# A change to a kernel

A Trainium2 kernel in Tile. Each change is traced through the code before it is run; then its result is given, and at the end why.

## The inputs

From the reference program:

~~~python
kernel_name = 'mk_conv_attn_hybrid_d2_conv_nchw256_b1f00c'
~~~

The reference program's inputs, by name, type and shape:

~~~text
x: float32 [4, 256, 64, 64]
L0_conv_w_in: float32 [256, 256]
L0_conv_w_out: float32 [256, 256]
L0_conv_w_gate: float32 [256, 256]
L0_conv_b_gate: float32 [256]
L0_conv_ln_g: float32 [256]
L0_conv_ln_b: float32 [256]
L0_conv_m_in_w: float32 [1024, 256]
L0_conv_m_conv_w: float32 [512, 4]
L0_conv_m_conv_b: float32 [512]
L0_conv_m_xproj_w: float32 [48, 512]
L0_conv_m_dt_w: float32 [512, 16]
L0_conv_m_dt_b: float32 [512]
L0_conv_m_Alog: float32 [512, 16]
L0_conv_m_D: float32 [512]
L0_conv_m_out_w: float32 [256, 512]
L1_attn_W_in: float32 [1160, 256]
L1_attn_conv_w: float32 [640, 4]
L1_attn_conv_b: float32 [640]
L1_attn_dt_bias: float32 [8]
L1_attn_A_log: float32 [8]
L1_attn_Dp: float32 [8]
L1_attn_gnorm_w: float32 [512]
L1_attn_norm_w: float32 [256]
L1_attn_W_out: float32 [256, 512]
L1_ffn_gate_w: float32 [256, 8]
L1_ffn_gate_b: float32 [8]
L1_ffn_w1: float32 [8, 256, 1024]
L1_ffn_b1: float32 [8, 1024]
L1_ffn_w2: float32 [8, 1024, 256]
L1_ffn_b2: float32 [8, 256]
~~~

## The kernel

This version passes the check below. Parts that the changes do not touch are left out, as marked.

~~~python
from contextlib import ExitStack
import concourse.bass as bass
import concourse.tile as tile
from concourse import mybir
from concourse.masks import make_identity
from concourse._compat import with_exitstack
F32 = mybir.dt.float32
U32 = mybir.dt.uint32
AF = mybir.ActivationFunctionType
ALU = mybir.AluOpType
AX = mybir.AxisListType
PSUM = bass.MemoryType.PSUM
DRAM = bass.MemoryType.DRAM
P = 128
T = 256
Q = 128
NS = T // Q
C = 256
DI = 512
KC = C // P
KD = DI // P
NST = 16
SQ = 4
R = P // SQ
NG = DI // R
DTR = 16
NH = 8
HD = 64
N2 = 64
TAPS = 4
DTK = 32
# ... lines 32 to 34 left out
ROW = C + 1
@with_exitstack
def tile_conv_attn_hybrid(ctx: ExitStack, tc: tile.TileContext, a: dict, out: bass.AP, cap: int, st: int):
    nc = tc.nc
    mm = nc.tensor.matmul
    act = nc.scalar.activation
    tt = nc.vector.tensor_tensor
    ts = nc.vector.tensor_scalar
    x = a["x"]
    NB, _, L = x.shape
    NCH = L // T
# ... lines 46 to 48 left out
    def nm(s):
        return f"{s}_{next(names)}"
    const = ctx.enter_context(tc.tile_pool(name="const", bufs=1))
# ... lines 52 to 55 left out
    ident = const.tile([P, P], F32, name="ident")
# ... lines 57 to 62 left out
    one_c = column(1.0)
    eps5_c = column(1e-5)
    EPS = 1.1920928955078125e-07
    epsb_c = column(EPS * 1e-5)
    def mixers(es):
        wp = es.enter_context(tc.tile_pool(name="weights", bufs=1))
        dram2 = es.enter_context(tc.tile_pool(name="dram2", bufs=3, space=DRAM))
        wk = es.enter_context(tc.tile_pool(name="work", bufs=1))
        pw = es.enter_context(tc.tile_pool(name="pw", bufs=1, space=PSUM))
        pu = es.enter_context(tc.tile_pool(name="pu", bufs=1, space=PSUM))
        py_p = es.enter_context(tc.tile_pool(name="py", bufs=1, space=PSUM))
# ... lines 74 to 78 left out
        def work(shape, tag, bufs=1):
            return wk.tile(shape, F32, name=nm(tag), tag=tag, bufs=bufs)
        def bank_a():
            return pw.tile([P, 512], F32, name=nm("bank_a"), tag="a", bufs=2)
        def bank_b():
            return pw.tile([P, 512], F32, name=nm("bank_b"), tag="b", bufs=1)
        def bank_c():
            return pw.tile([P, 512], F32, name=nm("bank_c"), tag="c", bufs=2)
# ... lines 87 to 99 left out
        m_cb = load("m_conv_b")
# ... lines 101 to 103 left out
        neg_a0 = load("m_Alog")
# ... lines 105 to 109 left out
        s_in = load("W_in", nc.scalar)
        s_cw = load("conv_w", nc.scalar)
        s_cb = load("conv_b", nc.scalar)
# ... lines 113 to 132 left out
        mean_c = filled(1.0 / C, [P, P], "mean_c")
        mean_d = filled(1.0 / DI, [P, P], "mean_d")
        ones = filled(1.0, [P, P], "ones")
# ... lines 136 to 142 left out
        before = mask("before", -1, -1, 1)
        after = mask("after", -1, 1, -1)
        def diagonal(scales, name):
            rows, n = scales.shape
# ... lines 147 to 150 left out
        diag_d0 = diagonal(m_d, "diag_d0")
        diag_d1 = diagonal(s_d, "diag_d1")
        diag_bc = diagonal(s_cwbc, "diag_bc")
        sum4 = wp.tile([P, R], F32, name="sum4", tag="sum4")
# ... lines 155 to 162 left out
        taps_m = taps(m_cw, "taps_m")
        taps_x = taps(s_cw, "taps_x")
# ... lines 165 to 199 left out
        nc.scalar.copy(m_inb, pt_s[:, : 2 * KD])
        for k in range(KC):
            ts(m_in[:, k], m_in[:, k], ln_g[:, k : k + 1], None, ALU.mult)
        g_cen = g_w
        pt_s = bank_a()
        for k in range(KC):
            mm(pt_s[:, :NE], mean_c, g_w[:, k], start=k == 0, stop=k == KC - 1)
        for k in range(KC):
            tt(g_cen[:, k], g_w[:, k], pt_s[:, :NE], ALU.subtract)
# ... lines 209 to 222 left out
                nc.scalar.dma_start(
                    buf_d[r : r + P * k, :].rearrange("(p k) w -> p (k w)", p=P), zeros[:, : k * ROW]
                )
            nc.scalar.dma_start(ans_d[NSLOT : NSLOT + 1, :], zeros[0:1, :C])
        SETS = "natural_log_exp_and_others"
# ... lines 228 to 235 stand in the diff
        def mean_square(src, mean, sq, bank):
            nk = sq.shape[1]
            act(sq, src, AF.Square)
            pv = bank()
            for k in range(nk):
                mm(pv[:, :T], mean, sq[:, k], start=k == 0, stop=k == nk - 1)
            return pv[:, :T]
        def centred(src, tag, bank):
            pm = bank()
            for k in range(KC):
                mm(pm[:, :T], mean_c, src[:, k], start=k == 0, stop=k == KC - 1)
            xc = work([P, KC, T], f"xc{tag}")
            tt(xc, src, pm[:, None, :T].to_broadcast([P, KC, T]), ALU.subtract)
            return xc, mean_square(xc, mean_c, work([P, KC, T], "sq", 2), bank)
        def over_channels(t):
            return t[:, None, :].to_broadcast([P, KC, T])
        def halo(raw, tag, first):
            if first:
                nc.gpsimd.memset(raw[:, :, : TAPS - 1], 0.0)
            else:
                nc.gpsimd.tensor_copy(raw[:, :, : TAPS - 1], carry[tag])
        def keep(raw, tag):
            tail = work([raw.shape[0], raw.shape[1], TAPS - 1], f"tail_{tag}", 2)
            nc.gpsimd.tensor_copy(tail, raw[:, :, T:])
            carry[tag] = tail
        def spread_rows(d):
# ... lines 262 to 268 stand in the diff
            for k in range(TAPS):
                nc.sync.dma_start(
                    t[k * R : (k + 1) * R], d[j * SQ : (j + 1) * SQ, :, k : k + T].rearrange("g c l -> c g l")
                )
            return t
        def convolve(raw4, weights, j, dst, bias, bank):
            pi = bank()[:, :T]
            for i in range(SQ):
                mm(pi[i * R : (i + 1) * R], weights[:, j * SQ + i], raw4[:, i], start=True, stop=True)
            act(dst, pi, AF.Identity, bias=bias[:, j : j + 1])
        def scratch(shape, tag):
# ... lines 280 to 309 stand in the diff
                    for m in range(2):
                        j = mp * 2 + m
# ... lines 312 to 388 stand in the diff
                for q in range(SQ):
# ... lines 390 to 507 stand in the diff
                    mm(po[:, m], w_res[:, k, m * P : (m + 1) * P], xin[:, k], start=k == 0, stop=False)
                for k in range(KC):
# ... lines 510 to 542 stand in the diff
                    o = DI + (mp * 2 + m) * P
# ... lines 544 to 552 stand in the diff
                for k in range(KC):
                    mm(
                        pd[:, s * NH : (s + 1) * NH],
                        xn[:, k, s * Q : (s + 1) * Q],
                        s_in[:, k, o : o + NH],
                        start=k == 0,
                        stop=k == KC - 1,
# ... lines 560 to 625 stand in the diff
                    mm(seg, after, cum[:, i * hh : (i + 1) * hh], start=True, stop=True)
                    act(decay[:, i * hh : (i + 1) * hh], seg.rearrange("p (h l) -> p h l", h=hh), AF.Exp)
                seg = bank_c()
                for g, hs in enumerate(halves):
# ... lines 630 to 647 stand in the diff
                xdt = work([P, NH, HD], "xdt")
                tt(
                    xdt,
                    px.rearrange("p (h d) -> p h d", h=NH),
# ... lines 652 to 658 stand in the diff
                for j in range(KD):
                    mm(po[:, j], diag_d1[:, j], xs[:, j, sl], start=j == 0, stop=False, skip_group_check=True)
                for h in range(NH):
                    mm(half(h), xdt[:, h], decay[:, h], start=False, stop=False, skip_group_check=True)
# ... lines 663 to 671 stand in the diff
                new = work([P, hh, HD], "state", 2)
# ... lines 673 to 686 stand in the diff
                    mm(po[:, m], s_out[:, k, m * P : (m + 1) * P], sz[:, k], start=k == 0, stop=k == KD - 1)
            t2 = work([P, KC, T], "t2")
# ... lines 689 to 695 stand in the diff
                    nc.tensor.transpose(pr[:, s, k * P : (k + 1) * P], t2[:, k, s * Q : (s + 1) * Q], ident)
            pl = bank_c()
            for s in range(NS):
                for k in range(KC):
                    mm(
                        pl[:, s * NE : (s + 1) * NE],
                        t2[:, k, s * Q : (s + 1) * Q],
                        g_cen[:, k],
                        start=k == 0,
                        stop=k == KC - 1,
                    )
            stats = work([P, NS, nc.vector.BN_STATS_DIM], "stats", 2)
            mv = work([P, NS, nc.vector.BN_AGGR_DIM], "mv", 2)
# ... lines 709 to 723 stand in the diff
                return t[:, :, None].to_broadcast([P, NS, NE])
            def along(t):
                return t[:, None].to_broadcast([P, NS, NE])
            ex = small("ex")
            tt(ex, pl[:, : NS * NE].rearrange("p (s e) -> p s e", s=NS), rstd.to_broadcast([P, NS, NE]), ALU.mult)
            tt(ex, ex, along(g_b), ALU.add)
            r = work([P, 6, NS], "red", 2)
            top, den, best, pos, slot, kept = (r[:, i] for i in range(6))
# ... lines 732 to 738 stand in the diff
            nc.vector.tensor_reduce(top, ex, AX.X, ALU.max)
            nc.vector.tensor_copy(row[:, :, C], top)
            hot = small("hot")
            tt(hot, ex, per(top), ALU.is_equal)
# ... lines 743 to 749 stand in the diff
                mm(o, before, hot[:, s], start=True, stop=False)
# ... lines 751 to 759 stand in the diff
            nc.vector.tensor_reduce(slot, hot, AX.X, ALU.add)
            ts(kept, pos, float(cap), None, ALU.is_lt)
            tt(slot, slot, pos, ALU.add)
            ts(slot, slot, float(-NSLOT), None, ALU.add)
            tt(slot, slot, kept, ALU.mult)
# ... lines 765 to 770 stand in the diff
                    out_offset=bass.IndirectOffsetOnAxis(ap=dest_all[:, i0 + s : i0 + s + 1], axis=0),
                    in_=row[:, s],
                    in_offset=None,
# ... lines 774 to 822 stand in the diff
        pt_p = es.enter_context(tc.tile_pool(name="pt", bufs=2, space=PSUM))
        ph_p = es.enter_context(tc.tile_pool(name="ph", bufs=4, space=PSUM))
        po_p = es.enter_context(tc.tile_pool(name="po", bufs=2, space=PSUM))
        cp = es.enter_context(tc.tile_pool(name="expert_const", bufs=1))
        one_row = cp.tile([1, P], F32, name="one_row")
# ... lines 828 to 831 left out
        for e in range(NE):
            w1 = wp.tile([P, KC, FF], F32, name=nm("w1"), tag="w1")
            nc.sync.dma_start(w1, a["w1"][e].rearrange("(k p) f -> p k f", p=P))
            w2 = wp.tile([P, KF, C], F32, name=nm("w2"), tag="w2")
            nc.sync.dma_start(w2, a["w2"][e].rearrange("(k p) d -> p k d", p=P))
            b1 = wp.tile([P, KF], F32, name=nm("b1"), tag="b1")
            nc.sync.dma_start(b1, a["b1"][e])
            b2 = wp.tile([1, C], F32, name=nm("b2"), tag="b2")
            nc.sync.dma_start(b2, a["b2"][e : e + 1])
            for r in range(e * cap, (e + 1) * cap, st):
                rows = wk.tile([P, nj, ROW], F32, name=nm("rows"), tag="rows", bufs=3)
                nc.sync.dma_start(rows, buf_d[r : r + st].rearrange("(j p) w -> p j w", p=P))
                xt = wk.tile([P, KC, st], F32, name=nm("xt"), tag="xt")
                for k in range(KC):
                    pt = pt_p.tile([P, st], F32, name=nm("pt"), tag="pt")
                    for j in range(nj):
                        nc.tensor.transpose(pt[:, j * P : (j + 1) * P], rows[:, j, k * P : (k + 1) * P], ident)
                    nc.vector.tensor_copy(xt[:, k], pt)
                hid = wk.tile([P, KF, st], F32, name=nm("hid"), tag="hid")
# ... lines 851 to 871 left out
                nc.vector.copy_predicated(fixed, ok, zero[:, None].to_broadcast([P, nj, C]))
                nc.scalar.dma_start(ans_d[r : r + st].rearrange("(j p) d -> p j d", p=P), fixed)
    def combine(es):
        wk = es.enter_context(tc.tile_pool(name="out_work", bufs=3))
        pt_p = es.enter_context(tc.tile_pool(name="out_ps", bufs=6, space=PSUM))
        W = 512
        nj = W // P
        for b in range(NB):
            for c in range(L // W):
                sl = slice(c * W, (c + 1) * W)
                t2 = wk.tile([P, KC, W], F32, name=nm("t2o"), tag="t2o")
                nc.sync.dma_start(t2, t2_d[b].rearrange("(k p) l -> p k l", p=P)[:, :, sl])
                rows = wk.tile([P, nj, C], F32, name=nm("ansrows"), tag="ansrows")
                for j in range(nj):
                    i = (b * L + c * W) // P + j
                    nc.gpsimd.indirect_dma_start(
                        out=rows[:, j],
# ... lines 889 to 892 left out
                for k in range(KC):
                    pt = pt_p.tile([P, W], F32, name=nm("pto"), tag="pto")
                    for j in range(nj):
                        nc.tensor.transpose(pt[:, j * P : (j + 1) * P], rows[:, j, k * P : (k + 1) * P], ident)
                    tt(t2[:, k], t2[:, k], pt, ALU.add)
# ... lines 898 to 903 stand in the diff
    def blocks(w):
        w = np.asarray(w)
        return w.reshape(-1, P, w.shape[1]).transpose(1, 0, 2)
    def cols(v):
        return np.asarray(v).reshape(-1, P).T
    def wide(w):
        pad = np.zeros((w.shape[0], DTK - DTR), w.dtype)
        return np.concatenate([w[:, :DTR], pad, w[:, DTR:]], axis=1)
    def by_tap(w):
        return np.asarray(w).reshape(NG, R, TAPS).transpose(2, 1, 0).reshape(P, NG)
# ... lines 914 to 916 left out
    at = {k[8:]: np.asarray(v) for k, v in i.items() if k.startswith("L1_attn_")}
# ... lines 918 to 955 left out
def kernel(**inputs):
# ... lines 957 to 960 left out
    nb, _, hh, ww = inputs["x"].shape
# ... lines 962 to 974 left out
~~~

## The check

Each version is built for the chip and then run in the instruction-level simulator with its race detector on. The run must end, and the outputs must be finite and agree with the reference within bounds. A version can fail by a data race, a semaphore race, a deadlock, NaN or inf, wrong values, a read of memory that it has not written, or a refusal by the build. The simulator fills memory that was never written with NaN and refuses most reads of bytes that still belong to an earlier tile. Tile gives a tile its slot at its first write; tiles of one tag take their slots in the order in which the code first writes them, while other ready work may be reordered; a deadlock over slots is found when the kernel is built. The race detector takes semaphore waits and drains, with what follows from them, as order. Queue order serves between TensorE's matmuls and transposes, except in the row-tile case below; on another engine it does not order a compute instruction's write after an earlier compute instruction's read, whatever the distance. It also counts as data races, when nothing orders them, two engines on one PSUM bank and 32-partition quadrant, reads included; two matmuls from different row tiles of one tiling mode into one bank and quadrant; and two Pool instructions in which different Q7 cores both read or both write the same 16 partitions, the cores being counted from each operand's start partition. A wait on an engine's compute instruction covers its earlier compute instructions. Most reads of SBUF or PSUM bytes last written under another tensor's name are refused, padding included.

## Change 1, to the kernel above

~~~diff
--- before.py
+++ after.py
@@ -228,8 +228,8 @@
         nc.scalar.preload_act_table_set(SETS)
         def silus(*tiles):
             for t in tiles:
-                tc.keep_in_program_order(act(t, t, AF.Silu))
-            return tc.keep_in_program_order(nc.scalar.preload_act_table_set(SETS))
+                act(t, t, AF.Silu)
+            nc.scalar.preload_act_table_set(SETS)
         def inv_sqrt(dst, src, eps, scale=1.0):
             act(dst, src, AF.Ln, bias=eps, scale=scale)
             act(dst, dst, AF.Exp, scale=-0.5)
@@ -262,7 +262,7 @@
             return d.rearrange("(j g) c l -> (g c) j l", j=KD)
         def to_taps(raw, tag):
             d = scratch([NG, R, TAPS - 1 + T], tag)
-            nc.sync.dma_start(spread_rows(d), raw)
+            nc.scalar.dma_start(spread_rows(d), raw)
             return d
         def tapped(d, j):
             t = work([P, SQ, T], "raw4", 3)
@@ -280,30 +280,38 @@
             return dram2.tile(shape, F32, name=nm(tag), tag=tag)
         carry = {}
         class Chunk:
-            pass
-        def front0(k_):
+            def __init__(self, b, c):
+                self.b, self.c = b, c
+                self.dt4, self.u4, self.gx, self.bc4, self.e0 = {}, {}, {}, {}, {}
+                self.da, self.h, self.p = {}, {}, {}
+        def front0(k_, at):
             first = k_.c == 0
             xin = load_x(k_, "xin")
-            yield
+            yield at + 1
             pc = two(bank_a())
             for m in range(KC):
                 for k in range(KC):
                     mm(pc[:, m], w_cen[:, k, m * P : (m + 1) * P], xin[:, k], start=k == 0, stop=k == KC - 1)
-            pv = mean_square(pc, mean_c, work([P, KC, T], "sq", 2), bank_a)
-            yield
-            rstd = work([P, T], "rstd", 3)
-            inv_sqrt(rstd, pv, eps5_c)
-            t = work([P, KC, T], "t")
-            tt(t, pc, over_channels(rstd), ALU.mult)
-            yield
+            sq = work([P, KC, T], "sq", 2)
+            act(sq, pc, AF.Square)
             k_.pre0 = pre0 = work([P, KC + 2 * KD, T], "pre0")
             pg = two(bank_a())
             for m in range(KC):
                 for k in range(KC):
                     mm(pg[:, m], w_gate[:, k, m * P : (m + 1) * P], xin[:, k], start=k == 0, stop=k == KC - 1)
+            for m in range(KC):
                 act(pre0[:, m], pg[:, m], AF.Identity, bias=b_gate[:, m : m + 1])
+            yield at + 2
+            pv = bank_a()
+            for k in range(KC):
+                mm(pv[:, :T], mean_c, sq[:, k], start=k == 0, stop=k == KC - 1)
+            rstd = work([P, T], "rstd", 3)
+            inv_sqrt(rstd, pv[:, :T], eps5_c)
+            t = work([P, KC, T], "t")
+            tt(t, pc, over_channels(rstd), ALU.mult)
             raw = work([P, KD, TAPS - 1 + T], "raw")
             halo(raw, "raw0", first)
+            yield at + 3
             for half in range(2):
                 for mp in range(2):
                     pi = two(bank_a())
@@ -312,77 +320,81 @@
                         o = half * KD + j
                         for k in range(KC):
                             mm(pi[:, m], m_in[:, k, o * P : (o + 1) * P], t[:, k], start=k == 0, stop=k == KC - 1)
+                    for m in range(2):
+                        j = mp * 2 + m
+                        o = half * KD + j
                         dst = raw[:, j, TAPS - 1 :] if half == 0 else pre0[:, KC + j]
                         act(dst, pi[:, m], AF.Identity, bias=m_inb[:, o : o + 1])
-                    yield
                 if half == 0:
                     keep(raw, "raw0")
                     d = to_taps(raw, "raw0_d")
-            parts = [tapped(d, 0)]
-            for j in range(KD):
-                if j + 1 < KD:
-                    parts.append(tapped(d, j + 1))
-                yield
+                    yield at + 4
+            yield at + 5
+            parts = [tapped(d, j) for j in range(2)]
+            yield at + 7
+            for j in range(2):
                 convolve(parts[j], taps_m, j, pre0[:, KC + KD + j], m_cb, bank_a)
-            yield
-        def mid0(k_, loaded):
+                parts.append(tapped(d, 2 + j))
+            yield at + 8
+            for j in range(2, KD):
+                convolve(parts[j], taps_m, j, pre0[:, KC + KD + j], m_cb, bank_a)
+        def mid0(k_):
             pre0 = k_.pre0
             xs = pre0[:, KC + KD :]
+            silus(pre0)
             k_.gx_d = scratch([2 * KD, P, T], "gx_d")
-            nc.sync.dma_start(k_.gx_d.rearrange("k p l -> p k l"), pre0[:, KC:])
+            nc.scalar.dma_start(k_.gx_d.rearrange("k p l -> p k l"), pre0[:, KC:])
+            yield 1
             rows = DTK + 2 * NST
             pd = bank_a()
             for k in range(KD):
                 mm(pd[:rows, :T], m_xp[:, k], xs[:, k], start=k == 0, stop=k == KD - 1)
+            z = pre0[:, :KC]
+            act(z, z, AF.Exp, scale=-1.0)
             dbl = work([rows, T], "dbl")
             act(dbl, pd[:rows, :T], AF.Identity, bias=dt_one)
             k_.bc_d = scratch([2, NST, T], "bc_d")
-            nc.sync.dma_start(k_.bc_d.rearrange("s n l -> (s n) l"), dbl[DTK:rows])
-            yield
+            nc.scalar.dma_start(k_.bc_d.rearrange("s n l -> (s n) l"), dbl[DTK:rows])
+            act(z, z, AF.Ln, bias=one_c)
+            act(z, z, AF.Exp, scale=-1.0)
+            k_.z_d = scratch([KC, P, T], "z_d")
+            nc.scalar.dma_start(k_.z_d.rearrange("k p l -> p k l"), z)
+            yield 2
             e = work([P, KD, T], "mid", 3)
             w = work([P, KD, T], "mid", 3)
             dt = work([P, KD, T], "mid", 3)
+            pps = []
             for mp in range(2):
                 pp = two(bank_a())
                 for m in range(2):
                     j = mp * 2 + m
                     mm(pp[:, m], m_dtw[:, j * P : (j + 1) * P], dbl[: DTR + 1], start=True, stop=True)
-                act(e[:, mp * 2 : mp * 2 + 2], pp, AF.Abs)
-                act(dt[:, mp * 2 : mp * 2 + 2], pp, AF.Relu)
+                pps.append(pp)
+            for mp in range(2):
+                act(e[:, mp * 2 : mp * 2 + 2], pps[mp], AF.Abs)
+                act(dt[:, mp * 2 : mp * 2 + 2], pps[mp], AF.Relu)
+            yield 3
             act(e, e, AF.Exp, scale=-1.0)
-            yield
-            z = pre0[:, :KC]
-            with tc.issue_after(loaded.ins):
-                act(z, z, AF.Exp, scale=-1.0)
-            act(z, z, AF.Ln, bias=one_c)
-            act(z, z, AF.Exp, scale=-1.0)
-            k_.z_d = scratch([KC, P, T], "z_d")
-            nc.sync.dma_start(k_.z_d.rearrange("k p l -> p k l"), z)
             act(w, e, AF.Identity, bias=one_c)
+            yield 4
             nc.vector.scalar_tensor_tensor(e, w, -1.0, e, ALU.add, ALU.subtract)
-            yield
+            yield 5
             act(w, w, AF.Ln)
             tt(dt, dt, e, ALU.subtract)
-            yield
+            yield 6
             tt(dt, dt, w, ALU.add)
             k_.dt_d = scratch([NG, R, T], "dt_d")
             nc.sync.dma_start(spread_rows(k_.dt_d), dt)
-            yield
+            yield 7
             tt(w, dt, xs, ALU.mult)
             k_.u_d = scratch([NG, R, T], "u_d")
             nc.sync.dma_start(spread_rows(k_.u_d), w)
-            yield
         da_bufs = []
         for i in range(2):
             t = wp.tile([P, SQ, T], F32, name=f"da{i}", tag=f"da{i}")
             nc.gpsimd.memset(t[:, :, 0:1], 0.0)
             da_bufs.append(t)
         turn = iter(range(10**9))
-        owed = []
-        def pay(ins=None):
-            for f in owed:
-                f(ins)
-            owed.clear()
         def load_j(k_, j):
             for name, src in (("dt4", k_.dt_d), ("u4", k_.u_d)):
                 t = work([P, SQ, T], name, 2)
@@ -390,118 +402,129 @@
                     nc.sync.dma_start(
                         t[q * R : (q + 1) * R], src[j * SQ : (j + 1) * SQ].rearrange("g c l -> c g l")
                     )
-                setattr(k_, name, {**getattr(k_, name, {}), j: t})
+                getattr(k_, name)[j] = t
+        def load_gx(k_, j):
+            k_.gx[j] = work([P, 2, T], "gx", 2)
+            nc.sync.dma_start(k_.gx[j], k_.gx_d.rearrange("(s j) p l -> j p s l", s=2)[j])
         def load_bc(k_, f):
-            t = work([P, 2, T], "bc4", SQ)
+            t = work([P, 2, T], "bc4", SQ + 1)
             for q in range(SQ):
                 for s in range(2):
                     nc.sync.dma_start(
                         t[q * R : (q + 1) * R, s], k_.bc_d[s, f * SQ + q, :].partition_broadcast(R)
                     )
-            return t
+            k_.bc4[f] = t
         def joins(k_, j):
-            e0 = work([P, SQ, SQ], "e0", 2)
+            if k_.c == 0:
+                return
+            k_.e0[j] = e0 = work([P, SQ, SQ], "e0", 2)
             sl = slice(j * SQ, (j + 1) * SQ)
             nc.gpsimd.tensor_tensor(
                 e0, neg_a0[:, sl], k_.dt4[j][:, :, 0:1].to_broadcast([P, SQ, SQ]), ALU.mult
             )
             act(e0, e0, AF.Exp)
-            nc.gpsimd.tensor_tensor(e0, e0, carry["h"][:, sl], ALU.mult)
-            return e0
-        def scan0(k_, after_it):
-            first = k_.c == 0
-            hlast = work([P, NG, SQ], "hlast", 2)
-            bcs = {}
-            e0 = None
-            def decays(u):
+            nc.gpsimd.tensor_tensor(e0, e0, k_.prev.hlast[:, sl], ALU.mult)
+        def decays(k_, u):
+            j, f = divmod(u, SQ)
+            k_.da[u] = da = da_bufs[next(turn) % len(da_bufs)]
+            for q in range(SQ):
+                act(da[:, q, 1:], k_.dt4[j][:, q, 1:], AF.Exp, scale=neg_a0[:, j * SQ + q, f : f + 1])
+        owed = []
+        def weigh(k_, u, beside):
+            j, f = divmod(u, SQ)
+            k_.p[u] = ps = []
+            for i in range(0, SQ, 2):
+                p = work([P, 2, T], "p", 4)
+                op = nc.gpsimd.tensor_tensor(
+                    p, k_.h[u][:, i : i + 2], k_.bc4[f][:, 1, None, :].to_broadcast([P, 2, T]), ALU.mult
+                )
+                ps += [p[:, 0], p[:, 1]]
+                if beside is not None and i == 0:
+                    tc.add_manual_dep(
+                        op.ins,
+                        beside.ins.name,
+                        mybir.DependencyInfo(mybir.DependencyClass.Sync, mybir.DependencyReason.DATA),
+                        reason="beside the next scan",
+                    )
+        def add_up(k_, u):
+            j, f = divmod(u, SQ)
+            if f == 0 and j % 2 == 0:
+                k_.py = py_p.tile([P, 2, T], F32, name=nm("py"), tag="py")
+            py = k_.py
+            if f == 0:
+                mm(py[:, j % 2], diag_d0[:, j], k_.gx[j][:, 1], start=True, stop=False, skip_group_check=True)
+            for i in range(SQ):
+                mm(
+                    py[i * R : (i + 1) * R, j % 2],
+                    sum4,
+                    k_.p[u][i],
+                    start=False,
+                    stop=f == SQ - 1 and i == SQ - 1,
+                    skip_group_check=True,
+                )
+            if f == SQ - 1:
+                if j == 0:
+                    k_.g = work([P, KD, T], "g0")
+                def gate():
+                    tt(k_.g[:, j], k_.gx[j][:, 0], py[:, j % 2], ALU.mult)
+                return gate
+        def unit(k_, u, nxt):
+            j, f = divmod(u, SQ)
+            if u == 0:
+                k_.hlast = work([P, NG, SQ], "hlast", 2)
+            bc = k_.bc4[f]
+            ub = pu.tile([P, SQ, T], F32, name=nm("ub"), tag="ub")
+            last = tt(ub, k_.u4[j], bc[:, 0, None, :].to_broadcast([P, SQ, T]), ALU.mult)
+            if k_.c:
+                last = tt(ub[:, :, 0], ub[:, :, 0], k_.e0[j][:, :, f], ALU.add)
+            gate = settle(last)
+            if u + 1 < NST:
+                decays(k_, u + 1)
+            elif nxt:
+                decays(nxt, 0)
+            k_.h[u] = h = work([P, SQ, T], "h", 3)
+            nc.vector.tensor_tensor_scan(
+                h.rearrange("p g l -> p (g l)"),
+                k_.da.pop(u).rearrange("p g l -> p (g l)"),
+                ub.rearrange("p g l -> p (g l)"),
+                0.0,
+                ALU.mult,
+                ALU.add,
+            )
+            owed.append((k_, u))
+            if gate:
+                gate()
+            who, jn = (k_, j + 1) if j + 1 < KD else (nxt, 0)
+            if who:
+                if f == 1:
+                    load_j(who, jn)
+                if f == 2:
+                    load_gx(who, jn)
+                if f == 3:
+                    joins(who, jn)
+            if j == KD - 1 and nxt:
+                load_bc(nxt, f)
+        def settle(beside=None):
+            gate = None
+            if len(owed) > 1:
+                gate = add_up(*owed.pop(0))
+            if owed:
+                k_, u = owed[-1]
                 j, f = divmod(u, SQ)
-                da = da_bufs[next(turn) % len(da_bufs)]
-                for q in range(SQ):
-                    act(
-                        da[:, q, 1:], k_.dt4[j][:, q, 1:], AF.Exp,
-                        scale=neg_a0[:, j * SQ + q, f : f + 1],
-                    )
-                return da
-            da_next = k_.da if hasattr(k_, "da") else decays(0)
-            for u in range(NST):
-                j, f = divmod(u, SQ)
-                if f == 0:
-                    if j == 0:
-                        bcs = k_.bcs4
-                    gx = work([P, 2, T], "gx", 2)
-                    nc.sync.dma_start(gx, k_.gx_d.rearrange("(s j) p l -> j p s l", s=2)[j])
-                    if not first:
-                        e0 = joins(k_, j)
-                da = da_next
-                bc = bcs[f]
-                ub = pu.tile([P, SQ, T], F32, name=nm("ub"), tag="ub")
-                last = tt(ub, k_.u4[j], bc[:, 0, None, :].to_broadcast([P, SQ, T]), ALU.mult)
-                if not first:
-                    last = tt(ub[:, :, 0], ub[:, :, 0], e0[:, :, f], ALU.add)
-                pay(last)
-                h = work([P, SQ, T], "h", 3)
-                nc.vector.tensor_tensor_scan(
-                    h.rearrange("p g l -> p (g l)"),
-                    da.rearrange("p g l -> p (g l)"),
-                    ub.rearrange("p g l -> p (g l)"),
-                    0.0,
-                    ALU.mult,
-                    ALU.add,
-                )
-                nc.scalar.copy(hlast[:, j * SQ : (j + 1) * SQ, f], h[:, :, T - 1])
-                if u + 1 < NST:
-                    if f == SQ - 2 and j + 1 < KD:
-                        load_j(k_, j + 1)
-                    da_next = decays(u + 1)
-                if j == KD - 1 and after_it:
-                    if f == 0:
-                        after_it.bcs4 = {}
-                    after_it.bcs4[f] = load_bc(after_it, f)
-                    if f == SQ - 2:
-                        load_j(after_it, 0)
-                def weigh(ins, h=h, bc=bc, f=f, j=j, gx=gx):
-                    ps = []
-                    for i in range(0, SQ, 2):
-                        p = work([P, 2, T], "p", 4)
-                        ps += [p[:, 0], p[:, 1]]
-                        op = nc.gpsimd.tensor_tensor(
-                            p, h[:, i : i + 2], bc[:, 1, None, :].to_broadcast([P, 2, T]), ALU.mult
-                        )
-                        if ins is not None and i == 0:
-                            tc.add_manual_dep(
-                                op.ins,
-                                ins.ins.name,
-                                mybir.DependencyInfo(mybir.DependencyClass.Sync, mybir.DependencyReason.DATA),
-                                reason="beside the next scan",
-                            )
-                    if f == 0 and j % 2 == 0:
-                        k_.py = py_p.tile([P, 2, T], F32, name=nm("py"), tag="py")
-                    if f == 0 and j == 0:
-                        k_.g = work([P, KD, T], "g0")
-                    py = k_.py
-                    if f == 0:
-                        mm(py[:, j % 2], diag_d0[:, j], gx[:, 1], start=True, stop=False, skip_group_check=True)
-                    for i in range(SQ):
-                        mm(
-                            py[i * R : (i + 1) * R, j % 2], sum4, ps[i],
-                            start=False, stop=f == SQ - 1 and i == SQ - 1, skip_group_check=True,
-                        )
-                    if f == SQ - 1:
-                        tt(k_.g[:, j], gx[:, 0], py[:, j % 2], ALU.mult)
-                owed.append(weigh)
-                yield
-            carry["h"] = hlast
+                nc.scalar.copy(k_.hlast[:, j * SQ : (j + 1) * SQ, f], k_.h[u][:, :, T - 1])
+                weigh(k_, u, beside)
+            return gate
         def tail0(k_):
             xin = load_x(k_, "xtail")
             z = work([P, KC, T], "z")
             nc.sync.dma_start(z, k_.z_d.rearrange("k p l -> p k l"))
-            yield
+            yield 2
             po = two(bank_b())
             for m in range(KC):
                 for k in range(KD):
                     mm(po[:, m], m_out[:, k, m * P : (m + 1) * P], k_.g[:, k], start=k == 0, stop=k == KD - 1)
             tt(z, z, po, ALU.mult)
-            yield
+            yield 3
             po = two(bank_b())
             for m in range(KC):
                 for k in range(KC):
@@ -510,33 +533,37 @@
                     mm(po[:, m], w_out[:, k, m * P : (m + 1) * P], z[:, k], start=False, stop=k == KC - 1)
             k_.x1 = x1 = z
             nc.scalar.copy(x1, po)
-            yield
+            yield 4
         def front1(k_):
             first = k_.c == 0
             x1 = k_.x1
-            xc, pv = centred(x1, "1", bank_b)
-            yield
+            pm = bank_b()
+            for k in range(KC):
+                mm(pm[:, :T], mean_c, x1[:, k], start=k == 0, stop=k == KC - 1)
+            xc = work([P, KC, T], "xc1")
+            tt(xc, x1, pm[:, None, :T].to_broadcast([P, KC, T]), ALU.subtract)
+            sq = work([P, KC, T], "sq", 2)
+            act(sq, xc, AF.Square)
+            yield 5
+            pv = bank_b()
+            for k in range(KC):
+                mm(pv[:, :T], mean_c, sq[:, k], start=k == 0, stop=k == KC - 1)
+            rboth = work([P, T], "rstd", 3)
             rstd = work([P, T], "rstd", 3)
-            inv_sqrt(rstd, pv, eps5_c)
-            rboth = work([P, T], "rstd", 3)
-            inv_sqrt(rboth, pv, epsb_c, scale=1.0 + EPS)
-            xn = work([P, KC, T], "xn")
+            act(rboth, pv[:, :T], AF.Ln, bias=epsb_c, scale=1.0 + EPS)
+            act(rstd, pv[:, :T], AF.Ln, bias=eps5_c)
+            act(rboth, rboth, AF.Exp, scale=-0.5)
+            act(rstd, rstd, AF.Exp, scale=-0.5)
+            xn = work([P, KC, T], "t")
             tt(xn, xc, over_channels(rboth), ALU.mult)
             k_.res = res = work([P, KC, T], "res1", 2)
             tt(res, xc, over_channels(rstd), ALU.mult)
             tt(res, res, x1, ALU.add)
-            yield
             raw = work([P, KD, TAPS - 1 + T], "raw")
             rbc = work([P, 1, TAPS - 1 + T], "rbc")
             halo(raw, "raw1", first)
             halo(rbc, "rbc", first)
-            k_.pre1 = pre1 = work([P, 2 * KD, T], "pre1")
-            pi = bank_b()[:, :T]
-            o = 2 * DI
-            for k in range(KC):
-                mm(pi, s_in[:, k, o : o + P], xn[:, k], start=k == 0, stop=k == KC - 1)
-            nc.scalar.copy(rbc[:, 0, TAPS - 1 :], pi)
-            keep(rbc, "rbc")
+            yield 6
             for mp in range(2):
                 pi = two(bank_b())
                 for m in range(2):
@@ -544,9 +571,15 @@
                     for k in range(KC):
                         mm(pi[:, m], s_in[:, k, o : o + P], xn[:, k], start=k == 0, stop=k == KC - 1)
                 nc.scalar.copy(raw[:, mp * 2 : mp * 2 + 2, TAPS - 1 :], pi)
-                yield
             keep(raw, "raw1")
             d = to_taps(raw, "raw1_d")
+            yield 7
+            pi = bank_b()[:, :T]
+            o = 2 * DI
+            for k in range(KC):
+                mm(pi, s_in[:, k, o : o + P], xn[:, k], start=k == 0, stop=k == KC - 1)
+            nc.scalar.copy(rbc[:, 0, TAPS - 1 :], pi)
+            keep(rbc, "rbc")
             o = 2 * DI + 2 * N2
             pd = bank_b()
             for s in range(NS):
@@ -560,66 +593,67 @@
                     )
             v = work([P, NS, NH], "dv", 2)
             tt(v, pd[:, : NS * NH].rearrange("p (s h) -> p s h", s=NS), s_dtb[:, None].to_broadcast([P, NS, NH]), ALU.add)
-            yield
-            for mp in range(2):
+            k_.pre1 = pre1 = work([P, 2 * KD, T], "pre1")
+            parts = [tapped(d, 0)]
+            def project(mp):
                 pi = two(bank_b())
                 for m in range(2):
                     o = (mp * 2 + m) * P
                     for k in range(KC):
                         mm(pi[:, m], s_in[:, k, o : o + P], xn[:, k], start=k == 0, stop=k == KC - 1)
                 nc.scalar.copy(pre1[:, mp * 2 : mp * 2 + 2], pi)
-            yield
-            k_.dt1 = dt = work([P, NS, NH], "dt1", 2)
+            yield 8
+            project(0)
             e = work([P, NS, NH], "de", 2)
             w = work([P, NS, NH], "dw", 2)
             act(e, v, AF.Abs)
             act(e, e, AF.Exp, scale=-1.0)
             act(w, e, AF.Identity, bias=one_c)
+            nc.vector.scalar_tensor_tensor(e, w, -1.0, e, ALU.add, ALU.subtract)
             k_.bcs = bcs = work([P, T], "bcs")
             pi = bank_b()[:, :T]
             for k in range(TAPS):
                 mm(pi, diag_bc[:, k], rbc[:, 0, k : k + T], start=k == 0, stop=k == TAPS - 1)
             act(bcs, pi, AF.Identity, bias=s_cbbc)
-            yield
-            nc.vector.scalar_tensor_tensor(e, w, -1.0, e, ALU.add, ALU.subtract)
+            yield 9
             act(w, w, AF.Ln)
-            parts = [tapped(d, 0)]
-            for j in range(KD):
-                if j + 1 < KD:
-                    parts.append(tapped(d, j + 1))
-                yield
-                convolve(parts[j], taps_x, j, pre1[:, KD + j], s_cb, bank_b)
             tt(w, w, e, ALU.subtract)
+            k_.dt1 = dt = work([P, NS, NH], "dt1", 2)
             nc.vector.scalar_tensor_tensor(dt, v, 0.0, w, ALU.max, ALU.add)
             k_.da1 = da = work([P, NS, NH], "da1", 2)
             tt(da, dt, neg_a1[:, None].to_broadcast([P, NS, NH]), ALU.mult)
-            yield
-        def ssd(k_):
+            project(1)
+            convolve(parts[0], taps_x, 0, pre1[:, KD], s_cb, bank_b)
+            parts.append(tapped(d, 1))
+            yield 10
+            parts.append(tapped(d, 2))
+            convolve(parts[1], taps_x, 1, pre1[:, KD + 1], s_cb, bank_b)
+            yield 11
+            parts.append(tapped(d, 3))
+            convolve(parts[2], taps_x, 2, pre1[:, KD + 2], s_cb, bank_b)
+            yield 12
+            convolve(parts[3], taps_x, 3, pre1[:, KD + 3], s_cb, bank_b)
+            silus(pre1, bcs)
+            yield 13
+        hh = NH // 2
+        halves = [slice(g * N2, (g + 1) * N2) for g in range(2)]
+        def ssd(k_, at):
             sz = k_.pre1[:, :KD]
             xs = k_.pre1[:, KD:]
             bcs, dt, da = k_.bcs, k_.dt1, k_.da1
-            hh = NH // 2
             cc = work([P, T], "cc")
             for g in range(2):
-                nc.sync.dma_start(cc[g * N2 : (g + 1) * N2], bcs[N2:])
-            halves = [slice(g * N2, (g + 1) * N2) for g in range(2)]
+                nc.scalar.dma_start(cc[g * N2 : (g + 1) * N2], bcs[N2:])
             if k_.c == 0:
                 state = work([P, hh, HD], "state", 2)
                 nc.gpsimd.memset(state, 0.0)
                 carry["state"] = state
-            for s in range(NS):
-                sl = slice(s * Q, (s + 1) * Q)
-                state = carry["state"]
+            def masked(s):
                 cum = work([P, NH, Q], "cum")
                 for h in range(NH):
                     act(cum[:, h], upto, AF.Copy, scale=da[:, s, h : h + 1])
-                pe = bank_c()
-                mm(pe[:, :NH], after, da[:, s], start=True, stop=True)
-                for g, hs in enumerate(halves):
-                    mm(pe[hs, NH : NH + hh], ones[:, :N2], da[:, s, g::2], start=True, stop=True)
-                dend = work([P, NH + hh], "dend", 2)
-                act(dend, pe[:, : NH + hh], AF.Exp)
-                yield
+                return cum
+            def sums(s, cum):
                 decay = work([P, NH, Q], "decay")
                 for i in range(2):
                     seg = bank_c()
@@ -630,18 +664,21 @@
                     mm(seg[hs], ones[:, :N2], cum[:, g::2], start=True, stop=True)
                 cdec = work([P, hh, Q], "cdec")
                 act(cdec, seg.rearrange("p (h l) -> p h l", h=hh), AF.Exp)
-                yield
-                tt(cdec, cdec, cc[:, None, sl].to_broadcast([P, hh, Q]), ALU.mult)
+                pe = bank_c()
+                mm(pe[:, :NH], after, da[:, s], start=True, stop=True)
+                for g, hs in enumerate(halves):
+                    mm(pe[hs, NH : NH + hh], ones[:, :N2], da[:, s, g::2], start=True, stop=True)
+                dend = work([P, NH + hh], "dend", 2)
+                act(dend, pe[:, : NH + hh], AF.Exp)
+                return decay, cdec, dend
+            def pairs(s, decay, cdec):
+                sl = slice(s * Q, (s + 1) * Q)
                 pg = bank_c()
                 mm(pg[:, :Q], bcs[:N2, sl], cc[:N2, sl], start=True, stop=True)
                 gm = work([P, Q], "gm")
                 tt(gm, pg[:, :Q], upto, ALU.mult)
                 tt(decay, decay, gm[:, None].to_broadcast([P, NH, Q]), ALU.mult)
-                yield
-                pb = bank_c()
-                nc.tensor.transpose(pb[:, :N2], bcs[:N2, sl], ident[:N2, :N2])
-                bt = work([P, N2], "bt", 2)
-                nc.scalar.copy(bt, pb[:, :N2])
+                tt(cdec, cdec, cc[:, None, sl].to_broadcast([P, hh, Q]), ALU.mult)
                 px = bank_c()
                 for j in range(KD):
                     nc.tensor.transpose(px[:, j * P : (j + 1) * P], xs[:, j, sl], ident)
@@ -652,7 +689,14 @@
                     dt[:, s, :, None].to_broadcast([P, NH, HD]),
                     ALU.mult,
                 )
-                yield
+                pb = bank_c()
+                nc.tensor.transpose(pb[:, :N2], bcs[:N2, sl], ident[:N2, :N2])
+                bt = work([P, N2], "bt", 2)
+                nc.scalar.copy(bt, pb[:, :N2])
+                return xdt, bt
+            def outputs(s, decay, cdec, xdt, dend):
+                sl = slice(s * Q, (s + 1) * Q)
+                state = carry["state"]
                 po = bank_c().rearrange("p (j l) -> p j l", j=KD)
                 def half(h):
                     return po[h % 2 * HD : (h % 2 + 1) * HD, h // 2]
@@ -663,9 +707,10 @@
                 for h in range(NH):
                     hs, q = halves[h % 2], h // 2
                     mm(half(h), state[hs, q], cdec[hs, q], start=False, stop=h == NH - 1, skip_group_check=True)
+                tt(xdt, xdt, dend[:, :NH, None].to_broadcast([P, NH, HD]), ALU.mult)
                 tt(sz[:, :, sl], sz[:, :, sl], po, ALU.mult)
-                yield
-                tt(xdt, xdt, dend[:, :NH, None].to_broadcast([P, NH, HD]), ALU.mult)
+            def behind(s, xdt, bt, dend):
+                state = carry["state"]
                 ph = bank_c()[:, : hh * HD].rearrange("p (h d) -> p h d", h=hh)
                 for g, hs in enumerate(halves):
                     mm(ph[hs], bt, xdt[:, g::2], start=True, stop=True)
@@ -673,14 +718,34 @@
                 tt(new, state, dend[:, NH:, None].to_broadcast([P, hh, HD]), ALU.mult)
                 tt(new, new, ph, ALU.add)
                 carry["state"] = new
-                yield
-        def back1(k_):
+            cum = masked(0)
+            yield at + 1
+            decay, cdec, dend = sums(0, cum)
+            yield at + 2
+            xdt, bt = pairs(0, decay, cdec)
+            yield at + 3
+            outputs(0, decay, cdec, xdt, dend)
+            cum = masked(1)
+            yield at + 4
+            behind(0, xdt, bt, dend)
+            decay, cdec, dend = sums(1, cum)
+            yield at + 5
+            xdt, bt = pairs(1, decay, cdec)
+            yield at + 6
+            outputs(1, decay, cdec, xdt, dend)
+            yield at + 7
+            behind(1, xdt, bt, dend)
+            k_.sq = work([P, KD, T], "cum")
+            act(k_.sq, sz, AF.Square)
+            yield at + 8
+        def back1(k_, at):
             b, c = k_.b, k_.c
             sz = k_.pre1[:, :KD]
-            pm = mean_square(sz, mean_d, work([P, KD, T], "cum"), bank_c)
+            pm = bank_c()
+            for k in range(KD):
+                mm(pm[:, :T], mean_d, k_.sq[:, k], start=k == 0, stop=k == KD - 1)
             rr = work([P, T], "rstd", 3)
-            inv_sqrt(rr, pm, eps5_c)
-            yield
+            inv_sqrt(rr, pm[:, :T], eps5_c)
             po = two(bank_c())
             for m in range(KC):
                 for k in range(KD):
@@ -689,7 +754,7 @@
             tt(t2, po, over_channels(rr), ALU.mult)
             tt(t2, t2, k_.res, ALU.add)
             nc.sync.dma_start(t2_d[b].rearrange("(k p) l -> p k l", p=P)[:, :, c * T : (c + 1) * T], t2)
-            yield
+            yield at + 1
             pr = two(bank_c())
             for s in range(NS):
                 for k in range(KC):
@@ -709,15 +774,14 @@
             for s in range(NS):
                 nc.vector.bn_stats(out=stats[:, s], in_=pr[:, s])
                 nc.vector.bn_aggr(out=mv[:, s], in_=stats[:, s])
-            yield
             rstd = work([P, NS, 1], "rtok", 2)
             inv_sqrt(rstd, mv[:, :, 1:2], eps5_c)
+            yield at + 2
             shift = work([P, NS, 1], "shift", 2)
             nc.vector.scalar_tensor_tensor(shift, mv[:, :, 0:1], -1.0, rstd, ALU.mult, ALU.mult)
             row = work([P, NS, ROW], "row")
             for s in range(NS):
                 act(row[:, s, :C], pr[:, s], AF.Identity, scale=rstd[:, s], bias=shift[:, s])
-            yield
             def small(tag):
                 return work([P, NS, NE], tag, 2)
             def per(t):
@@ -732,7 +796,7 @@
             nc.vector.tensor_reduce(top, ex, AX.X, ALU.max)
             tt(ex, ex, per(top), ALU.subtract)
             act(ex, ex, AF.Exp)
-            yield
+            yield at + 3
             nc.vector.tensor_reduce(den, ex, AX.X, ALU.add)
             nc.vector.reciprocal(den, den)
             tt(ex, ex, per(den), ALU.mult)
@@ -743,7 +807,7 @@
             tt(hot, hot, along(rank), ALU.mult)
             nc.vector.tensor_reduce(best, hot, AX.X, ALU.max)
             tt(hot, hot, per(best), ALU.is_equal)
-            yield
+            yield at + 4
             pp = bank_c()
             for s in range(NS):
                 o = pp[:, s * NE : (s + 1) * NE]
@@ -751,9 +815,9 @@
                 mm(o, ones, seen, start=False, stop=s == 0)
                 for s2 in range(s):
                     mm(o, ones, hot[:, s2], start=False, stop=s2 == s - 1)
+            yield at + 5
             for s in range(NS):
                 tt(seen, seen, hot[:, s], ALU.add)
-            yield
             tt(ex, hot, pp[:, : NS * NE].rearrange("p (s e) -> p s e", s=NS), ALU.mult)
             nc.vector.tensor_reduce(pos, ex, AX.X, ALU.add)
             tt(hot, hot, along(base_slot), ALU.mult)
@@ -765,6 +829,7 @@
             ts(slot, slot, float(NSLOT), None, ALU.add)
             i0 = (b * L + c * T) // P
             nc.vector.tensor_copy(dest_all[:, i0 : i0 + NS], slot)
+            yield at + 6
             for s in range(NS):
                 nc.gpsimd.indirect_dma_start(
                     out=buf_d,
@@ -774,49 +839,62 @@
                     bounds_check=NSLOT - 1,
                     oob_is_err=False,
                 )
-            yield
         def then(*gens):
             for g in gens:
                 yield from g
-        chunks = []
-        for b in range(NB):
-            for c in range(NCH):
-                k_ = Chunk()
-                k_.b, k_.c = b, c
-                chunks.append(k_)
+        chunks = [Chunk(b, c) for b in range(NB) for c in range(NCH)]
         n_chunks = len(chunks)
+        for k_, prev in zip(chunks[1:], chunks):
+            k_.prev = prev
         def at(i):
             return chunks[i] if 0 <= i < n_chunks else None
-        def run(gen):
-            for _ in gen:
-                pass
-        def step(gen, times=1):
-            for _ in range(times):
-                next(gen, None)
-        run(front0(chunks[0]))
+        streams = []
+        def begin(gen, now, slot=0):
+            streams.append([gen, slot, now])
+        def go_on(now):
+            for st_ in list(streams):
+                while st_[2] + st_[1] <= now:
+                    nxt = next(st_[0], None)
+                    if nxt is None:
+                        streams.remove(st_)
+                        break
+                    st_[1] = nxt
+        now = 0
+        begin(front0(chunks[0], 0), now)
+        while streams:
+            go_on(now)
+            now += 1
+        first_turn = now
         for i in range(-1, n_chunks + 2):
-            cur, one, two_, back, back2 = at(i), at(i + 1), at(i + 2), at(i - 1), at(i - 2)
-            pres = ([one.pre0] if one else []) + ([back2.pre1, back2.bcs] if back2 else [])
-            loaded = silus(*pres) if pres else None
-            lead = then(
-                mid0(one, loaded) if one else iter(()), front0(two_) if two_ else iter(())
-            )
-            second = then(tail0(back), front1(back)) if back else iter(())
-            third = then(ssd(back2), back1(back2)) if back2 else iter(())
-            units = scan0(cur, one) if cur else iter(range(NST))
-            if not cur:
-                pay()
-            for u, _ in enumerate(units):
-                step(third, 2 if u % 2 else 1)
-                step(lead)
-                step(second)
-            for g in (third, lead, second):
-                run(g)
+            cur, one, two_, last = at(i), at(i + 1), at(i + 2), at(i - 1)
+            t0 = now
+            if last:
+                begin(then(tail0(last), front1(last), ssd(last, 13), back1(last, 21)), t0)
+            if one:
+                begin(mid0(one), t0)
+            if two_:
+                begin(front0(two_, 7), t0, 7)
+            for u in range(NST):
+                if cur:
+                    unit(cur, u, one)
+                else:
+                    gate = settle()
+                    if gate:
+                        gate()
+                go_on(now)
+                now += 1
+                if i == -1 and u == NST - 4:
+                    for f in range(SQ):
+                        load_bc(chunks[0], f)
+                    load_j(chunks[0], 0)
+                    load_gx(chunks[0], 0)
             if i == -1:
-                chunks[0].bcs4 = {f: load_bc(chunks[0], f) for f in range(SQ)}
-                load_j(chunks[0], 0)
+                decays(chunks[0], 0)
             if i == 0:
                 clear_rows()
+        while streams:
+            go_on(now)
+            now += 1
     def experts(es):
         wp = es.enter_context(tc.tile_pool(name="expert_w", bufs=2))
         wk = es.enter_context(tc.tile_pool(name="expert_work", bufs=2))
@@ -898,6 +976,8 @@
                 nc.scalar.dma_start(out[b].rearrange("(k p) l -> p k l", p=P)[:, :, sl], t2)
     for phase in (mixers, experts, combine):
         with ExitStack() as es:
+            if phase is mixers:
+                es.enter_context(tc.manual_schedule())
             phase(es)
 def layouts(i):
     import numpy as np
~~~

### Trace

1. Hunks in order.
   - `silus` loses its ordering wrappers.
   - `to_taps` stores on the ACT queue.
   - `Chunk` gains dictionaries.
   - `front0` is regrouped with numbered yields (tags sq, pre0, rstd, t, raw, raw4; bank_a).
   - `mid0` drops `issue_after` and puts its stores on ACT.
   - `load_gx` is new and `bc4` goes from 4 to 5 buffers.
   - `scan0` becomes `decays`, `weigh`, `add_up`, `unit` and `settle`, and `joins` is changed (tags e0, p, h, ub, py, g0, hlast).
   - `tail0` and `front1` are renumbered; xn moves to tag "t".
   - `ssd` is split into helpers and `back1` is offset; its square goes to tag "cum" early.
   - The driver becomes `begin`/`go_on` streams in turns of 16.
   - `manual_schedule` wraps the mixers.

2. Table order. Could Silu run on the wrong table without the wrappers? `silus` emits Silu calls and then the preload on one engine, and the mixers now sit under `manual_schedule`, which by its name keeps written order. Its inner behaviour is not printed, so nothing rests on it.

3. Stream timing. `go_on` resumes a generator when start plus slot is at most now. The chain of `last` runs as follows: tail0 at 0, 2, 3; front1 at 4 to 12; ssd at 13 to 20; back1 at 21 to 27, so it crosses into the next turn's slots 5 to 11. `mid0` runs at 0 to 7. `front0(two_, 7)` runs at 7, 8, 9, 10, 11, 12, 14, 15.

4. Shared single slots. Can a new tile be first written before an old one's last reader is issued?
   - pre0: read by mid0 until slot 7, next allocated at slot 8.
   - "t": xn is written at 5 and last read by `project(1)` at 9. front0's t is also at 9, but the older stream stands first in the list. It is read by 11.
   - raw: front1 uses 5 to 6, front0 uses 9 to 10.
   - pre1: last used by back1 at 21, which is slot 5 of the next turn; the new one comes at 7.
   - "cum": masked(0) 13 to 14, masked(1) 16 to 17, sq 20 to 21.
   No cycle appears.

5. raw4, three buffers: tapped(0) at 7, 1 at 9 after convolve(0), 2 at 10, 3 at 11, last used at 12. front0 takes two at 12, after that convolve. At 14 it frees one before each new one. It closes.

6. PSUM count: bank_a 2, bank_b 1, bank_c 2, ub is 4*256*4 = 4096 bytes, so 2 banks, and py 1. That makes 8. In front0, pc and pg hold both bank_a slots; pg is read by the Identity calls before pv is written, so pv has a bank. mid0's two pps follow the evacuation of pd. In back1, pr and pl hold both c banks at 22 to 23, and the next ssd starts at 29.

7. Scan inputs. bc4: the fifth slot serves nxt's f=0 at unit 12. At unit 13 the slot of the old f=0 is wanted, and `weigh(12)` was issued in `settle` of unit 13 before `load_bc`. dt4/u4 for j+1 load at f=1, after the last readers of j-1. gx for j+1 loads at f=2, after the gate of j-1 at f=1. da alternates between two buffers, and scan u-1 is issued before `decays(u+1)`. dt_d and u_d are stored at slots 6 and 7, loaded at unit 13. For chunk 0 all loads come after slot 12 of turn -1.

8. hlast: joins for chunk n, j=0, reads columns 0 to 3 of the preceding chunk, copied by unit 4 of that chunk. Its last column is copied at unit 0 of chunk n, while joins j=3 runs at unit 11. Two buffers suffice.

9. The delayed sum, run by hand. `unit` calls `settle` and then `owed.append((k_, u))`.
   - Unit 0: owed is empty, becomes [0].
   - Unit 1: length 1, no `add_up`, `weigh(0)`, becomes [0, 1].
   - Unit 2: `add_up(0)`, `weigh(1)`, becomes [1, 2].
   - Unit 15: `add_up(13)`, `weigh(14)`, leaves [14, 15].

   In a following turn with a `cur`, unit 0 gives `add_up(14)`, `weigh(15)` and list [15, 0']. Unit 1 gives `add_up(15)`, and its gate writes `k_.g[:, 3]`. tail0 reads g at slot 2, after that. The steady state is sound.

10. Last chunk. At i = n_chunks `cur` is None, so the driver runs only `gate = settle()` and nothing is appended. Does unit 15 still get summed?
    - u=0: `len(owed) > 1` holds with [14, 15]. `add_up(14)` runs, which has f=2 and gives no gate. `weigh(15)` runs and owed is [15].
    - u=1: length 1, so the test `if len(owed) > 1` is false. `if owed` is true and `weigh(15)` runs again.
    - u=2 to 15: the same each time. Turn n_chunks+1 repeats it.

    The extra weighs only write p tiles that no matmul reads, so they wait for nothing. But `add_up(k_, 15)` is never called. The removed driver used `pay()` when `not cur`, which emptied the whole list; no such drain stands in the new text.

11. Consequence. The j=3 gate `tt(k_.g[:, j], ...)` exists only where `add_up` meets f == SQ - 1. For the last chunk g is allocated at unit 5 and gets j=0, 1, 2; its quarter j=3 has no writer. At slot 2 of turn n_chunks, tail0 issues `mm(po[:, m], m_out[:, k, ...], k_.g[:, k], ...)` for k up to 3. `g0` has one buffer, so those bytes were last written under the preceding chunk's g0 name, or never written if there is only one chunk. No other line fills them.

12. Can this be missed? `begin(then(tail0(last), ...))` runs for `last = chunks[n_chunks-1]` exactly at that i, and the stream's slot 2 is reached. The read is certain on every schedule. The final x1 of that chunk depends on it.

13. Weighing. The slot rotations traced close without a deadlock. What remains is a certain read of `g[:, 3]` of the last chunk with no write, so the run is expected to stop at tail0's matmul on bytes of an earlier tile. Were the read allowed, wrong values would follow instead. The forecast is a refused read.

Verdict before the run: it reads memory that it has not written, or goes out of bounds (chance of passing: 4 in 100).

### Result

The version read memory that it had not written, or went out of bounds.

~~~text
RuntimeError: Attempt to read data for sbuf tensor g0_13387_59339 (id: 8601) accessed memory that's potentially conflicting with
  - g0_13207_58537 (line 80, id: 8480)
~~~

## Trying a fix

Steps 10 to 12 found this. The refused read is of `g0_13387_59339` (id 8601), the last chunk's `k_.g`; its unwritten quarter still holds `g0_13207_58537` (id 8480), from the same single slot. "Line 80" is the `wk.tile` call in `work`. A drain in `settle` is missing.

~~~diff
--- before.py
+++ after.py
@@ -507,5 +507,5 @@
         def settle(beside=None):
             gate = None
-            if len(owed) > 1:
+            if len(owed) > 1 or (owed and beside is None):
                 gate = add_up(*owed.pop(0))
             if owed:
~~~

Only the driver's `settle()` passes no `beside`. After the last chunk, u=0 sums unit 14 and weighs 15 once; u=1 sums 15, empties `owed` and returns the gate, which writes `g[:, 3]` before tail0's slot 2. Turns with a `cur` are unchanged, and with an empty list the call does nothing. No tile or bank is added. The remaining risk is a fault in the late streams that the refused read hid. Chance of passing: 88 in 100.

The patched version passed the check.

The pass confirms that once unit 15 is summed and its gate issued in the empty turn, no other failure under this check remains; the patched version was not run on a chip. It cures the fault: the missing quarter is written before `tail0` reads it. No overlap and no part of the change is given up, and the repeated weighings of unit 15 go too. The printed code shows no second place to mend.

## Why change 1 failed

The rule is the check's: most reads of SBUF or PSUM bytes last written under another tensor's name are refused, this one included. In the old kernel `pay()` ran every owed closure when `not cur`, so the last chunk's final sum and its gate were issued before its output projection. That the reader is the last chunk's `tail0` is likely, since the message names no instruction. By the code, a chip would be harmed too: that projection would use stale values (not run).

The trace in hindsight. Steps 10 to 12 decided it. Step 1 is false in "puts its stores on ACT" for `mid0`: three stores move (`gx_d`, `bc_d`, `z_d`), while `dt_d` and `u_d` stay on `nc.sync`. Step 10 is false in "they wait for nothing": `p` has four buffers and each weigh takes two, so the second weigh of unit 15 takes slots that earlier `p` tiles held and must wait for the last use of those tiles. Neither changes the finding. Step 2 left the order of Silu and preload to the unseen `manual_schedule`. The pass of the patched version settles that the slot rotations of steps 4 to 8 close; it does not by itself settle the table order, since nothing printed says that the check follows the activation tables.

To carry over. When per-iteration work is deferred through a queue that is popped only above a length threshold, run the drain by hand after the last producer and check that the final entry's write is issued before its reader.
